# A change to a kernel

A Trainium2 kernel in Tile. Each change is traced through the code before it is run; then its result is given, and at the end why.

## The kernel

This version passes the check below. Parts that the changes do not touch are left out, as marked.

~~~python
import math
from contextlib import ExitStack
import numpy as np
import concourse.bacc as bacc
import concourse.bass as bass
import concourse.tile as tile
from concourse import mybir
from concourse.bass_utils import run_bass_kernel_spmd
F32 = mybir.dt.float32
AF = mybir.ActivationFunctionType
ALU = mybir.AluOpType
AX = mybir.AxisListType
PSUM = bass.MemoryType.PSUM
DRAM = bass.MemoryType.DRAM
P = 128
B = 4
HH = 56
TOK = HH * HH
NB = 448
NBLK = TOK // NB
# ... lines 21 to 25 left out
def bc(ap, axis, n):
    ap = ap.unsqueeze(axis)
    shape = list(ap.shape)
    shape[axis] = n
    return ap.to_broadcast(shape)
def blk(j):
    return slice(j * NB, (j + 1) * NB)
class Env:
    pass
# ... lines 35 to 62 left out
        flat = a.reshape(len(a), -1)
# ... lines 64 to 71 left out
    for n, shape, c in places:
# ... lines 73 to 81 left out
    k.nident = pool.tile([P, P], F32, name="c_nident")
    nc.vector.tensor_scalar_mul(k.nident, k.ident, -1.0)
    k.ones = pool.tile([P, P], F32, name="c_ones")
# ... lines 85 to 89 left out
    k.ones_px = pool.tile([P, P], F32, name="c_ones_px")
    nc.vector.memset(k.ones_px, 1.0 / (HH * P))
    k.eps = pool.tile([P, 1], F32, name="c_eps")
# ... lines 93 to 114 left out
def load_weights(k, pool, I, prefix, w=None, only=None, but=(), queue=None):
# ... lines 116 to 127 left out
    st = pool.tile([P, NBLK, 6], F32, tag=tag + "st", name="gn_st")
    for j in range(NBLK):
        nc.vector.bn_stats(st[:, j, :], xt[:, blk(j)])
    mv = pool.tile([P, 2], F32, tag=tag + "mv", name="gn_mv")
    nc.vector.bn_aggr(mv, st.rearrange("p a b -> p (a b)"))
    ps = psum.tile([P, 512], F32, tag="mm", name="gn_ps")
    nc.tensor.matmul(ps[:, 0:1], k.g4, mv[:, 0:1], start=True, stop=True)
    mr = pool.tile([P, 2], F32, tag=tag + "mr", name="gn_mr")
# ... lines 136 to 149 left out
    for j0 in range(0, NBLK, 4):
        js = list(range(j0, min(j0 + 4, NBLK)))
        n = 32 * len(js)
        pv = psum.tile([P, 512], F32, tag="acc", name="ln_pv")
# ... lines 154 to 157 left out
            sq = pool.tile([P, NB], F32, tag="sq", name="ln_sq", bufs=2)
# ... lines 159 to 170 left out
        k.nc.scalar.activation(out, ps, AF.Identity, bias=bias)
    else:
        k.nc.vector.tensor_scalar_add(out, ps, bias)
def copy(k, i, out, ps):
    if i % 2:
        k.nc.scalar.copy(out, ps)
    else:
        k.nc.vector.tensor_copy(out, ps)
def window_attention(k, w, xw, xf):
    nc, tc = k.nc, k.tc
    scale = 1.0 / math.sqrt(32.0)
    with ExitStack() as es:
        big = es.enter_context(tc.tile_pool(name="w_big", bufs=1))
        wk = es.enter_context(tc.tile_pool(name="w_wk", bufs=2))
        ps_s = es.enter_context(tc.tile_pool(name="w_ps_s", bufs=1, space=PSUM))
        psum = es.enter_context(tc.tile_pool(name="w_ps", bufs=2, space=PSUM))
        mr = group_norm_stats(k, wk, psum, xw, "g")
# ... lines 188 to 242 left out
    scale = 1.0 / math.sqrt(32.0)
# ... lines 244 to 249 left out
        big = es.enter_context(tc.tile_pool(name="w_big", bufs=1))
        wk = es.enter_context(tc.tile_pool(name="w_wk", bufs=2))
        psum = es.enter_context(tc.tile_pool(name="w_ps", bufs=2, space=PSUM))
        es.enter_context(tc.manual_schedule(engines={mybir.EngineType.PE, mybir.EngineType.Activation,
                                                     mybir.EngineType.DVE}))
# ... lines 255 to 269 left out
        scores, values, outs, columns = {}, {}, {}, {}
        def bank():
            return psum.tile([P, 512], F32, tag="mm", name="w_mm", bufs=4)
# ... lines 273 to 339 left out
    scale = 1.0 / math.sqrt(32.0)
    with ExitStack() as es:
        big = es.enter_context(tc.tile_pool(name="a_big", bufs=1))
        wk = es.enter_context(tc.tile_pool(name="a_wk", bufs=3))
        psum = es.enter_context(tc.tile_pool(name="a_ps", bufs=2, space=PSUM))
# ... lines 345 to 362 left out
        for c0 in range(0, NKC, 4):
# ... lines 364 to 414 left out
def fast_attention(k, w, xf):
    nc, tc = k.nc, k.tc
    scale = 1.0 / math.sqrt(32.0)
    heads = [slice(32 * h, 32 * h + 32) for h in range(4)]
    half = (slice(0, 64), slice(64, 128))
    with ExitStack() as es:
        big = es.enter_context(tc.tile_pool(name="f_big", bufs=1))
# ... lines 422 to 426 left out
        with tc.tile_pool(name="f_ln", bufs=2) as lk, tc.tile_pool(name="f_ps0", bufs=2, space=PSUM) as psum, \
# ... lines 428 to 454 left out
        wk = es.enter_context(tc.tile_pool(name="f_wk", bufs=2))
        ps = es.enter_context(tc.tile_pool(name="f_ps", bufs=1, space=PSUM))
        oT = big.tile([P, TOK], F32, name="f_oT")
        late = []
        n = 0
        def bank(turn):
            return ps.tile([P, (4, 3)[turn], 512], F32, tag="s%d" % turn, name="f_s%d" % turn)
        def slots(j, c):
            s = (96 * j + 4 * c) % RING
            return ring[:, s:s + 4, :]
        def sums(j, c, acc):
            if 0 < c < SUMMED:
                nc.vector.tensor_add(acc, slots(j, 0) if c == 1 else acc, slots(j, c))
# ... lines 468 to 493 left out
        with tc.manual_schedule(engines={mybir.EngineType.PE}):
# ... lines 495 to 533 left out
    nc.tensor.matmul(centred, k.centre, src, start=True, stop=True)
    squares[j] = pool.tile([P, centred.shape[1]], F32, tag="sq", name="n_sq")
    nc.scalar.activation(squares[j], centred, AF.Square)
def inverse_deviation(k, pool, psum, squares, bufs=2):
    nc = k.nc
    n = squares.shape[1]
    pv = psum.tile([P, 512], F32, tag="v", name="n_pv")
# ... lines 541 to 545 left out
def attention_bias(k, w, pool):
    nc = k.nc
    with k.tc.tile_pool(name="b_ps", bufs=1, space=PSUM) as psum:
        ps = psum.tile([P, 512], F32, name="b_p")
# ... lines 550 to 558 left out
        for i, (n, bias) in enumerate((("bvo", w.bo), ("fbq", w.bq), ("fbk", w.bk), ("fbv", w.bv))):
# ... lines 560 to 569 left out
    st = wk.tile([P, NBLK, 6], F32, name="i_st")
# ... lines 571 to 573 left out
    mv = wk.tile([P, 2], F32, name="i_mv")
    nc.vector.bn_aggr(mv, st.rearrange("p a b -> p (a b)"))
    ps = psum.tile([P, 512], F32, tag="mm", name="i_ps")
    nc.tensor.matmul(ps[:, 0:1], k.g4, mv[:, 0:1], start=True, stop=True)
    yield
    mr = k.mr[:, b, :]
# ... lines 580 to 588 left out
    sq = wk.tile([P, TOK], F32, name="i_sq")
    nc.scalar.activation(sq, x, AF.Square, bias=t[:, 0:1], scale=mr[:, 1:2])
    k.squares[b] = sq
    yield
def input_norms(k, x, pool, wk, psum, between):
    nc = k.nc
    k.mr = pool.tile([P, B, 2], F32, name="mr0")
    k.longest = pool.tile([1, 1], F32, name="longest")
    k.squares = {}
    tops = wk.tile([P, NBLK], F32, name="i_tops", bufs=1)
    banks = {}
    def measure(b):
        sq = k.squares.pop(b)
        for j in range(NBLK):
            n = NBLK * b + j
            q = n % 4
            if q == 0:
                banks[n // 4] = psum.tile([P, 512], F32, tag="i_len", name="i_len", bufs=3)
# ... lines 607 to 610 left out
    steps = [norm_steps(k, x[b], b, wk, psum) for b in range(B)]
    for _ in range(NBLK + 1):
# ... lines 613 to 622 left out
    for _ in between:
# ... lines 624 to 627 left out
    pt = psum.tile([P, 512], F32, tag="i_len", name="i_pt", bufs=3)
    nc.tensor.matmul(pt[0:1, :P], top, k.ident, start=True, stop=True)
    nc.vector.tensor_reduce(k.longest, pt[0:1, :P], AX.X, ALU.max)
def score_bounds(k, w, bounds, wk, psum, limits=(76.0, 64.0)):
    nc = k.nc
    ps = psum.tile([1, 2, 2, 2, P], F32, tag="z_p", name="z_p", bufs=1)
    for layer in range(2):
        for i, (wt, bias) in enumerate(((w.wq, w.bq), (w.wk, w.bk))):
            sq = wk.tile([P, P], F32, name="z_sq", bufs=4)
# ... lines 637 to 647 left out
        both = wk.tile([1, 2, 2, P], F32, name="z_both")
# ... lines 649 to 654 left out
        both, limit = bounds[layer]
# ... lines 656 to 673 left out
def mlp(k, w, xf, xw, x1, st):
    nc, tc = k.nc, k.tc
    N = 8 * WIN
    with ExitStack() as es:
        big = es.enter_context(tc.tile_pool(name="m_big", bufs=1))
        wk = es.enter_context(tc.tile_pool(name="m_wk", bufs=2))
        psum = es.enter_context(tc.tile_pool(name="m_ps", bufs=2, space=PSUM))
# ... lines 681 to 689 left out
        es.enter_context(tc.manual_schedule(engines={mybir.EngineType.PE}))
        squares = {}
# ... lines 692 to 700 left out
        for wi, ts in enumerate(parts):
# ... lines 702 to 719 left out
def edge_layer(k, w, x1, st):
# ... lines 721 to 724 left out
    with ExitStack() as es:
        big = es.enter_context(tc.tile_pool(name="e_big", bufs=1))
        wk = es.enter_context(tc.tile_pool(name="e_wk", bufs=2))
        psum = es.enter_context(tc.tile_pool(name="e_ps", bufs=2, space=PSUM))
        def bank():
            return psum.tile([P, 512], F32, tag="mm", name="e_mm")
        mr = group_norm_factors(k, wk, bank, st)
# ... lines 732 to 763 left out
        with tc.manual_schedule(engines={mybir.EngineType.PE, mybir.EngineType.Activation, mybir.EngineType.DVE}):
# ... lines 765 to 768 left out
            for j in range(NBLK):
# ... lines 770 to 772 left out
                at = {"d": 0, "p": nd}
# ... lines 774 to 797 left out
                sums = wk.tile([P, 4, NB], F32, name="e_sums")
# ... lines 799 to 817 left out
RS = np.r_[0:14, 40:56]
# ... lines 819 to 822 left out
def l2_constants():
# ... lines 824 to 843 left out
    def stacked(m):
        o = np.zeros((2, 64) + m.shape[2:])
        o[:, :56] = np.moveaxis(m, 1, 0)
        return o.reshape((P,) + m.shape[2:])
    c["fs"] = np.stack([stacked(pad(fh(RS, v)).transpose(0, 2, 1, 3).reshape(56, 2, P))
                        for v in (s, s * math.sqrt(2))], 1)
    fr = [stacked(pad(fh(RR, v))[:, 0]) for v in (s * math.sqrt(2), s)]
    c["fr"] = np.stack([fr[0], fr[1] @ sym], 1)
    v = fh(np.arange(56), 1.0 / NPIX)
    c["fx"] = stacked(v[:, 0])
    c["fv"] = np.concatenate([v, np.zeros((8,) + v.shape[1:]), v, np.zeros((8,) + v.shape[1:])])
    t = 2 * np.pi * np.outer(np.arange(56), h) / 56
# ... lines 856 to 863 stand in the diff
            m[:, 30 * ri + n] = (2 * (0 < r < 14), r not in (40, 41), 0 < r < 14, 0.5)
            if r == 42:
                m[:, 30 * ri + n] = (ri == 0, 1, 1, 1)
    c["qm"] = m.reshape(P, 4)
    m = np.zeros((2, 4, 16, 5))
    for ri in range(2):
        for n, r in enumerate((12, 13, 40, 41)):
            m[ri, n, :] = (r < 14, 0, r >= 40, 1, 2 * ri - 1)
            m[ri, n, 0, 0] *= 2
            m[ri, n, 0, 3] = 0.5
    c["qm4"] = m.reshape(P, 5)
    return {n: np.ascontiguousarray(v, f) for n, v in c.items()}
def l2_host(i):
# ... lines 877 to 900 left out
    at = [list(RS).index(r) for r in (12, 13, 40, 41)]
# ... lines 902 to 926 left out
    pv = np.stack([g["wPs"][0], g["wVs"][:, 0]])
# ... lines 928 to 943 left out
def normed_images(k, w, st, b, pools, x2d, xad, ready):
    nc = k.nc
    wk, psum = pools
    def tiny(name):
        return wk.tile([P, HH], F32, name="s_" + name)
# ... lines 949 to 962 left out
    mv = wk.tile([P, 2], F32, name="s_mv")
    nc.vector.bn_aggr(mv, rows.rearrange("p a b -> p (a b)"))
    ps = psum.tile([P, 512], F32, tag="t", name="s_pt")
    nc.tensor.matmul(ps[:, 0:1], k.g4, mv[:, 0:1], start=True, stop=True)
    half = [rows[:, :, i] for i in range(6)]
    mean, sq, d = tiny("mean"), tiny("sq"), tiny("d")
# ... lines 969 to 974 left out
    mr = wk.tile([P, 2], F32, name="s_mr")
# ... lines 976 to 1007 left out
    wk, psum = pools
    z = wk.tile([P, 33, 2 * HH], F32, name="s_z")
    xf = x.rearrange("p t h -> p (t h)")
    for t0 in range(0, HH, 14):
        ps = psum.tile([P, 512], F32, tag="row", name="s_pr")
# ... lines 1013 to 1021 left out
    for c0, c1, v in C_BLOCKS_S:
        ps = psum.tile([P, 512], F32, tag="acc", name="s_ps")
# ... lines 1024 to 1029 left out
    for ri in range(2):
# ... lines 1031 to 1033 left out
        ps = psum.tile([P, 512], F32, tag="acc", name="s_pr2")
        for i, (c0, c1, v) in enumerate(blocks):
# ... lines 1036 to 1038 left out
        for i, (c0, c1, v) in enumerate(blocks):
# ... lines 1040 to 1043 left out
    for c0 in range(0, 32, 4):
        ps = psum.tile([P, 512], F32, tag="acc", name="s_px")
# ... lines 1046 to 1050 left out
def spectra(k, w, st, x2d, xad):
# ... lines 1052 to 1055 left out
    with ExitStack() as es:
        wk = es.enter_context(tc.tile_pool(name="s_wk", bufs=2))
        psum = es.enter_context(tc.tile_pool(name="s_ps", bufs=3, space=PSUM))
        tiny = es.enter_context(tc.tile_pool(name="s_pt", bufs=1, space=PSUM))
        es.enter_context(tc.manual_schedule(engines={mybir.EngineType.PE, mybir.EngineType.Activation,
                                                     mybir.EngineType.DVE}))
# ... lines 1062 to 1064 left out
        for _ in norms[0]:
# ... lines 1066 to 1072 left out
def value_weights(k, I, w, dd):
    nc, tc = k.nc, k.tc
    with ExitStack() as es:
        wk = es.enter_context(tc.tile_pool(name="d_wk", bufs=1))
        load_weights(k, wk, I, "w2_", w, ("V", "Vrev", "P"))
        half = wk.tile([32, 2, HH], F32, name="d_half")
# ... lines 1079 to 1093 left out
        for ri in range(2):
            flat = d[:, ri].rearrange("p c r -> p (c r)")
# ... lines 1096 to 1119 left out
def attention_weights(k, I, w, st):
    nc, tc = k.nc, k.tc
    with ExitStack() as es:
        big = es.enter_context(tc.tile_pool(name="q_big", bufs=1))
        wk = es.enter_context(tc.tile_pool(name="q_wk", bufs=2))
# ... lines 1125 to 1127 left out
        g4 = big.tile([P, 2, 1, HEADS], F32, name="q_g4")
        score_weights(nc, wk, w.qk4[:, :, 0].rearrange("p x r (c h) -> p x r c h", c=1), w.qk4[:, :, 1], w.qks, k.qm4, g4)
        nc.vector.tensor_scalar_mul(g4[:, 1], g4[:, 1], k.qm4[:, 4:5])
        T = big.tile([P, B, 64], F32, name="q_T")
# ... lines 1132 to 1138 left out
        pv = big.tile([112, 16], F32, name="q_pv")
# ... lines 1140 to 1142 left out
        with tc.tile_pool(name="q_ps0", bufs=2, space=PSUM) as psum:
# ... lines 1144 to 1154 left out
        with tc.tile_pool(name="q_ps", bufs=1, space=PSUM) as psum:
            for bp in range(2):
# ... lines 1157 to 1161 left out
                def add(u, x, rows, b2, start=False, stop=False):
# ... lines 1163 to 1197 left out
        with tc.tile_pool(name="q_ps1", bufs=2, space=PSUM) as psum:
            at = st.AT.rearrange("p (i f) b t -> p b i f t", f=2)
            for b in range(B):
                for i0 in range(0, 8, 4):
                    pt = psum.tile([P, 4, P], F32, name="q_pt")
# ... lines 1203 to 1219 left out
def attend(k, st, dd, xad, xm):
    nc, tc = k.nc, k.tc
    with ExitStack() as es:
        mk = es.enter_context(tc.tile_pool(name="x_wk", bufs=1))
        dk = es.enter_context(tc.tile_pool(name="u_dk", bufs=3))
        wk = es.enter_context(tc.tile_pool(name="u_wk", bufs=2))
        psum = es.enter_context(tc.tile_pool(name="u_ps", bufs=2, space=PSUM))
# ... lines 1227 to 1229 left out
        def prepare(turn):
            if turn == len(turns):
                return
            g, n, bp = turns[turn]
            cs = slice(8 * g, 8 * g + 8)
# ... lines 1235 to 1241 left out
            bs = slice(2 * bp, 2 * bp + 2)
# ... lines 1243 to 1251 left out
        es.enter_context(tc.manual_schedule(engines={mybir.EngineType.PE, mybir.EngineType.Activation}))
        prepare(0)
        for turn, (g, n, bp) in enumerate(turns):
            cs = slice(8 * g, 8 * g + 8)
            x, px = ready.pop(turn)
            po = psum.tile([P, 512], F32, tag="acc", name="u_po")
            left = 16
            for i in (0, 1) if bp == 0 else (1, 0):
# ... lines 1260 to 1272 left out
                if left == 8:
                    prepare(turn + 1)
                    next(mixing, None)
            pc = po[:, :NB].rearrange("p (c r) -> p c r", c=8)
            re, im = st.y[:, bp, cs, 0, :], st.y[:, bp, cs, 1, :]
            if n == 1:
                nc.scalar.copy(im, pc)
            elif n == 2:
                nc.scalar.activation(re, pc, AF.Copy, scale=-1.0)
            else:
                nc.vector.tensor_add(re, re, pc)
                nc.vector.tensor_add(im, im, pc)
def attended_rows(k, st, yd):
# ... lines 1286 to 1300 stand in the diff
    parts = [(bp, w0) for bp in range(2) for w0 in range(0, P, 16)]
    loaded = {}
    def load(u):
        if u < len(parts):
            bp, w0 = parts[u]
            loaded[u] = xs = wk.tile([P, 16, HH], F32, name="x_xs", bufs=2)
            for b2, o in enumerate(halves):
                nc.scalar.dma_start(xs[o], xad[2 * bp + b2, w0:w0 + 16].rearrange("w t h -> t w h"))
    def bank():
        return psum.tile([P, 2, 512], F32, name="x_po", bufs=1)
    load(0)
    load(1)
    pn = bank()
    n = wk.tile([P, 2, 2], F32, name="x_n", bufs=1)
    nc.vector.memset(n, 0.0)
    mix = wk.tile([P, 2, HH], F32, name="x_mix", bufs=1)
    for b2, o in enumerate(halves):
        for bp in range(2):
            for i in range(2):
                nc.tensor.matmul(pn[o, 0, 2 * bp + i:2 * bp + i + 1], st.norm[0:1, 2 * bp + b2, i, :], k.ones[0:1, 0:1],
                                 start=True, stop=True)
        nc.vector.tensor_copy(n[o], pn[o, 0, :4].rearrange("p (b i) -> p b i", b=2))
    nc.vector.tensor_mul(mix, st.AbT, bc(n[:, :, 1], 2, HH))
    for o in halves:
        nc.vector.tensor_add(mix[o], mix[o], bc(k.ident[o, o], 1, 2))
    yield
# ... lines 1327 to 1335 stand in the diff
        po = bank()
        for i in range(2):
            for b2, o in enumerate(halves):
                nc.tensor.matmul(po[64 * i:64 * i + HH, b2, :NB], mix[o, bp, :],
# ... lines 1340 to 1342 left out
        for i, o in enumerate(halves):
            nc.scalar.copy(ev[o].rearrange("p b w h -> p b (w h)"), po[o, :, :NB])
            for b2 in range(2):
# ... lines 1346 to 1352 stand in the diff
        nc.vector.tensor_sub(m[:, 1, 0:1], m[:, 1, 0:1], rev[:, 1:2])
        nc.vector.tensor_scalar_mul(m[:, :, 0], m[:, :, 0], 0.5)
        nc.vector.tensor_scalar_mul(m[:, :, 1:], m[:, :, 1:], math.sqrt(2.0))
    inv = 1.0 / math.sqrt(HH + HH - 2)
    nc.vector.tensor_scalar_mul(w.W, w.W, inv)
# ... lines 1358 to 1573 stand in the diff
    nc.vector.bn_aggr(mv, st.rearrange("p a b -> p (a b)"))
    ps = bank()
    nc.tensor.matmul(ps[:, 0:1], k.g4, mv[:, 0:1], start=True, stop=True)
    mr = pool.tile([P, 2], F32, tag="mr", name="gf_mr")
    nc.vector.tensor_copy(mr[:, 0:1], ps[:, 0:1])
    t = pool.tile([P, 1], F32, tag="gt", name="gf_t")
    nc.vector.tensor_sub(t, mv[:, 0:1], mr[:, 0:1])
    nc.vector.tensor_mul(t, t, t)
    nc.vector.tensor_add(t, t, mv[:, 1:2])
    ps = bank()
    nc.tensor.matmul(ps[:, 0:1], k.g4, t, start=True, stop=True)
# ... lines 1585 to 1602 stand in the diff
    nc, tc = k.nc, k.tc
    with ExitStack() as es:
        cp = es.enter_context(tc.tile_pool(name="const", bufs=1))
# ... lines 1606 to 1612 stand in the diff
        x1w = x1p.tile([P, HH + 1, HH], F32, name="x1")
        x1 = x1w[:, :HH, :]
        dd = dp.tile([3, 4, 2, 16, NB], F32, name="dd")
        l2p = es.enter_context(tc.tile_pool(name="l2", bufs=1))
        with tc.tile_pool(name="w01", bufs=1) as wp, tc.tile_pool(name="io", bufs=1) as io:
            xw = io.tile([P, TOK], F32, name="xw")
            with ExitStack() as pre:
                xs = pre.enter_context(tc.tile_pool(name="i_x", bufs=B - 1))
                x = [xw] + [xs.tile([P, TOK], F32, name="i_x") for _ in range(B - 1)]
                w0, w1, w2 = Env(), Env(), Env()
                owners = (("const_", k), ("in_w0_", w0), ("in_w1_", w1), ("in_w2_", w2))
# ... lines 1624 to 1654 left out
            with tc.If(small_scores > 0) as small:
                for b in range(B):
                    first_layers(lambda *a: fast_windows(*a, k.mr[:, b, :]), fast_attention, I["x"][b], x2d[b],
                                 loaded=b == 0)
            with small.Else():
                with tc.For_i(0, B, 1) as b:
                    first_layers(window_attention, global_attention, I["x"][bass.ds(b, 1)].rearrange("b p t -> (b p) t"),
                                 x2d[bass.ds(b, 1)].rearrange("b p l n -> (b p) l n"))
        l3p = es.enter_context(tc.tile_pool(name="l3", bufs=1))
        load_weights(k, l3p, I, "w3_", w2)
        load_weights(k, l3p, I, "w2_", w2, only=CONV_WEIGHTS)
        st = Env()
# ... lines 1667 to 1673 stand in the diff
            with tc.tile_pool(name="sp", bufs=1) as sp:
                st.S = sp.tile([P, 2, 16, 64], F32, name="S")
                st.iS = sp.tile([P, 2, 16, 64], F32, name="iS")
                st.R = sp.tile([P, 2, 17, 64], F32, name="R")
                st.apart = dp.tile([8, 16, B, 64], F32, name="apart")
                spectra(k, w2, st, x2d, xad)
                x1s.close()
                value_weights(k, I, w2, dd)
                attention_weights(k, I, w2, st)
            ys = ExitStack()
            rp = ys.enter_context(tc.tile_pool(name="y", bufs=1, side="right"))
            st.y = rp.tile([P, 2, 32, 2, HH], F32, name="y")
# ... lines 1686 to 1692 stand in the diff
    arrays = {"in_x": window_order(i["x"])}
    for host in (l0_host, l1_host, l2_host, l3_host):
        arrays.update({"in_" + n: v for n, v in host(i).items()})
# ... lines 1696 to 1699 left out
    aps = {n: nc.dram_tensor(n, a.shape, mybir.dt.from_np(a.dtype), kind="ExternalInput").ap() for n, a in arrays.items()}
    out = nc.dram_tensor("out", (B, P, HH, HH), F32, kind="ExternalOutput").ap()
    with tile.TileContext(nc) as tc:
        k = Env()
# ... lines 1704 to 1708 left out
~~~

## The check

Each version is built for the chip and then run in the instruction-level simulator with its race detector on. The run must end, and the outputs must be finite and agree with the reference within bounds. A version can fail by a data race, a semaphore race, a deadlock, NaN or inf, wrong values, a read of memory that it has not written, or a refusal by the build. The simulator fills memory that was never written with NaN and refuses most reads of bytes that still belong to an earlier tile. Tile gives a tile its slot at its first write; tiles of one tag take their slots in the order in which the code first writes them, while other ready work may be reordered; a deadlock over slots is found when the kernel is built.

## Change 1, to the kernel above

~~~diff
--- before.py
+++ after.py
@@ -856,8 +856,8 @@
     c["gh"] = np.stack([np.concatenate([np.cos(t), -np.sin(t)]), np.concatenate([np.sin(t), np.cos(t)])], 1)
     a = 2 * np.pi * np.outer(np.arange(32), w) / 128
     ck = np.where(np.arange(32) == 0, 1.0, 2.0)[:, None]
-    c["gw"] = np.concatenate([ck * np.cos(a), -ck * np.sin(a)] * 2)
-    c["gv"] = np.concatenate([ck ** 0.5 * np.cos(a), -ck ** 0.5 * np.sin(a)] * 2)
+    c["gw"] = np.concatenate([np.stack([ck * np.cos(a), -ck * np.sin(a)], 1)] * 4)
+    c["gv"] = np.concatenate([np.stack([ck ** 0.5 * np.cos(a), -ck ** 0.5 * np.sin(a)], 1)] * 4)
     m = np.zeros((2, 64, 4))
     for ri in range(2):
         for n, r in enumerate(RS):
@@ -1286,15 +1286,15 @@
     nc, tc = k.nc, k.tc
     with tc.tile_pool(name="r_wk", bufs=1) as wk, tc.tile_pool(name="r_ps", bufs=4, space=PSUM) as psum:
         for bp in range(2):
-            yr = wk.tile([112, 2, 2, 32, 28], F32, name="r_y")
+            yr = wk.tile([112, 2, HH, 32], F32, name="r_y")
             for c0 in range(0, 32, 4):
                 pt = psum.tile([P, 4, P], F32, name="r_pt")
                 for i in range(4):
                     nc.tensor.transpose(pt[:112, i, :], st.y[:, bp, c0 + i].rearrange("p i r -> p (i r)"), k.ident)
                 for b2 in range(2):
-                    copy(k, b2, yr[:, b2, :, c0:c0 + 4, :],
-                         pt[:112, :, 64 * b2:64 * b2 + HH].rearrange("p c (t q) -> p q c t", q=2))
-            nc.sync.dma_start(yd[2 * bp:2 * bp + 2].rearrange("b p q c t -> p b q c t"), yr)
+                    copy(k, b2, yr[:, b2, :, c0:c0 + 4],
+                         pt[:112, :, 64 * b2:64 * b2 + HH].rearrange("p c t -> p t c"))
+            nc.sync.dma_start(yd[2 * bp:2 * bp + 2].rearrange("b p t c -> p b t c"), yr)
 def mix_images(k, st, wk, psum, xad, xm):
     nc = k.nc
     halves = (slice(0, HH), slice(64, 64 + HH))
@@ -1327,9 +1327,8 @@
     pm = bank()
     for b2, o in enumerate(halves):
         for bp in range(2):
-            nc.tensor.matmul(pm[0:1, b2, bp * HH:(bp + 1) * HH].rearrange("p (q t) -> p q t", q=2), n[o, bp, 0:1],
-                             mix[o, bp, :].rearrange("p (t q) -> p q t", q=2), start=True, stop=True)
-        nc.vector.tensor_scalar_mul(st.dc[:, b2::2], pm[0:1, b2, :2 * HH].rearrange("p (b q t) -> p b q t", b=2, q=2), -1.0)
+            nc.tensor.matmul(pm[0:1, b2, bp * HH:(bp + 1) * HH], n[o, bp, 0:1], mix[o, bp, :], start=True, stop=True)
+        nc.vector.tensor_scalar_mul(st.dc[:, b2::2], pm[0:1, b2, :2 * HH].rearrange("p (b t) -> p b t", b=2), -1.0)
     for u, (bp, w0) in enumerate(parts):
         yield
         xs = loaded.pop(u)
@@ -1346,7 +1345,7 @@
                 w2 = w0 + 8 * i
                 nc.scalar.dma_start(xm[2 * bp + b2, w2:w2 + 8].rearrange("w t h -> t w h"), ev[o, b2])
 CONV_WEIGHTS = ("M0", "M0rev", "M1", "M1rev", "ms", "nb")
-def conv_weights(k, w, pool):
+def conv_weights(k, w, pool, late):
     nc = k.nc
     for m, rev in ((w.M0, w.M0rev), (w.M1, w.M1rev)):
         nc.vector.tensor_add(m[:, 0, 0:1], m[:, 0, 0:1], rev[:, 0:1])
@@ -1358,216 +1357,329 @@
     w.Wr = pool.tile([P, 3, P], F32, name="Wr")
     nc.vector.tensor_scalar_mul(w.Wr, w.W, -1.0)
     nc.vector.tensor_add(w.Wr[:, 1, :], w.Wr[:, 1, :], k.ident)
-    w.bs = pool.tile([P, 1], F32, name="bs")
+    t = pool.tile([P, 10], F32, name="factors")
+    w.bs, w.bg, w.bo, w.nms, w.g12, w.g12m, w.g123, w.c1, w.ec1, w.gg = (t[:, i:i + 1] for i in range(10))
     nc.vector.tensor_scalar_mul(w.bs, w.b, inv * (HH + HH - 1))
-    w.bg = pool.tile([P, 1], F32, name="bg")
     nc.vector.tensor_mul(w.bg, w.nb[:, 2:3], w.ms[:, 0:1])
     nc.vector.tensor_add(w.bg, w.bg, w.nb[:, 3:4])
     nc.vector.tensor_add(w.bg, w.bg, w.ms[:, 1:2])
-    w.bo = pool.tile([P, 1], F32, name="bo")
     nc.vector.tensor_add(w.bo, w.nb[:, 1:2], w.nb[:, 5:6])
-    w.nms = pool.tile([P, 1], F32, name="nms")
     nc.vector.tensor_scalar_mul(w.nms, w.ms[:, 2:3], -1.0)
-def sample_output(k, w, st, b, pools, x2d, xm, yd, out):
+    nc.vector.tensor_mul(w.g12, w.ng[:, 1:2], w.ng[:, 2:3])
+    nc.vector.tensor_mul(w.g12m, w.g12, w.ms[:, 0:1])
+    nc.vector.tensor_mul(w.g123, w.g12, w.ng[:, 3:4])
+    nc.vector.tensor_mul(w.c1, w.ng[:, 1:2], w.ng[:, 1:2])
+    nc.vector.tensor_scalar_add(w.c1, w.c1, 1e-5)
+    nc.vector.tensor_scalar_mul(w.ec1, w.c1, 1e-5)
+    nc.vector.tensor_mul(w.gg, w.g12, w.g12)
+    w.slot = late.tile([P, 4, P], F32, name="slot")
+    nc.vector.tensor_copy(w.slot, bc(k.ident[:, 0::32], 2, P))
+    w.eps2 = pool.tile([P, 1], F32, name="eps2")
+    nc.vector.memset(w.eps2, 1e-10)
+def half_sample(k, w, st, b, half, whole, pools, x2d, xm, yd):
     nc = k.nc
-    big, wk, psum = pools
-    def flat(t):
-        return t.rearrange("p t h -> p (t h)")
+    wk, psum = pools
+    T, G = HH // 2, HH // 8
+    t0 = T * half
     def bank():
-        return psum.tile([P, 512], F32, tag="b", name="o_b")
+        return psum.tile([P, 512], F32, tag="b", name="o_b", bufs=2)
     def banks():
         return psum.tile([P, 2, 512], F32, tag="d", name="o_d", bufs=3)
-    def by_parity(t):
-        return t.rearrange("p (t q) -> p q t", q=2) if len(t.shape) == 2 else t.rearrange("p (t q) h -> p q t h", q=2)
-    def factor(var, gain, name):
-        r = wk.tile([P, HH], F32, tag=name, name="o_" + name)
-        nc.scalar.activation(r, var, AF.Sqrt, bias=k.eps)
-        nc.vector.reciprocal(r, r)
-        nc.vector.tensor_scalar_mul(r, r, gain)
-        return r
-    def square_sums(s2, j, t):
-        sq = wk.tile([P, 14, HH], F32, tag="sq", name="o_sq")
-        nc.scalar.activation(sq, t, AF.Square)
-        nc.vector.tensor_reduce(s2[:, 14 * j:14 * j + 14], sq, AX.X, ALU.add)
-    def over_w(s2):
-        ps = bank()
-        nc.tensor.matmul(ps[:, :HH], k.ones_px, s2, start=True, stop=True)
-        return ps[:, :HH]
-    def images(y, mat):
-        for j in range(4):
-            pv = bank()
-            for i in range(7):
-                for q in range(2):
-                    for ri in range(2):
-                        o = 64 * q + 32 * ri
-                        nc.tensor.matmul(pv[o:o + 32, i * HH:(i + 1) * HH], y[:, q, :, 7 * j + i], k.gh[:, ri, :],
-                                         start=True, stop=True)
-            v = wk.tile([P, 7 * HH], F32, tag="v", name="o_v")
-            nc.scalar.copy(v, pv[:, :7 * HH])
-            pd = banks()
-            for q in range(2):
-                o = slice(64 * q, 64 * q + 64)
-                nc.tensor.matmul(pd[:, q, :7 * HH], mat[o], v[o], start=True, stop=True)
-            yield j, slice(14 * j, 14 * j + 14), pd[:, :, :7 * HH].rearrange("p q (t h) -> p q t h", t=7)
-    def spectrum(src):
-        z = big.tile([P, 2, 32, 28], F32, tag="z", name="o_z")
-        for i, t0 in enumerate(range(0, 28, 8)):
-            n = min(8, 28 - t0)
-            ps = bank()
-            for t in range(n):
-                nc.tensor.matmul(ps[:, t * 64:(t + 1) * 64].rearrange("p (r c) -> p r c", r=2),
-                                 src[:, 2 * (t0 + t):2 * (t0 + t) + 2, :].rearrange("p t h -> p (t h)"),
-                                 k.fw[:, :, :32], start=True, stop=True)
-            nc.scalar.copy(z.rearrange("p r c t -> p (r c) t")[:, :, t0:t0 + n],
-                           ps[:, :n * 64].rearrange("p (t f) -> p f t", t=n))
+    def tile_of(shape, tag, bufs=2):
+        return wk.tile(shape, F32, tag=tag, name="o_" + tag, bufs=bufs)
+    def padded(tag):
+        t = tile_of([P, T, 64], tag, 4)
+        nc.gpsimd.memset(t[:, :, HH:], 0.0)
+        return t, t[:, :, :HH]
+    def slots(x, i):
+        return x.rearrange("p (g s) h -> p s g h", s=4)[:, 2 * i:2 * i + 2]
+    def over_h(y):
+        pv = banks()
+        for g in range(G):
+            nc.tensor.matmul(pv[:, g // 4, g % 4 * 112:g % 4 * 112 + 112],
+                             y[:, 4 * g:4 * g + 4, :].rearrange("p t c -> p (t c)"),
+                             k.gh.rearrange("p r h -> p (r h)"), start=True, stop=True)
+        return pv
+    def over_c(v, mat):
+        pd = banks(), banks()
+        for ri in range(2):
+            for s in range(4):
+                o = slice(32 * s, 32 * s + 32)
+                nc.tensor.matmul(pd[s // 2][:, s % 2, :G * HH].rearrange("p (g h) -> p g h", g=G), mat[o, ri, :],
+                                 v[o, :, ri, :], start=(ri == 0), stop=(ri == 1))
+        return [p[:, :, :G * HH].rearrange("p s (g h) -> p s g h", g=G) for p in pd]
+    def scaled(pv, f):
+        v = tile_of([P, G, 2, HH], "v", 3)
+        for g in range(G):
+            nc.scalar.activation(v[:, g].rearrange("p r h -> p (r h)"), pv[:, g // 4, g % 4 * 112:g % 4 * 112 + 112],
+                                 AF.Identity, scale=f[:, g:g + 1])
+        return v
+    def over_w(src):
+        ps = banks()
+        for t in range(T // 2):
+            nc.tensor.matmul(ps[:, t // 7, t % 7 * 64:t % 7 * 64 + 64].rearrange("p (r c) -> p r c", r=2),
+                             src[:, 2 * t:2 * t + 2, :].rearrange("p t h -> p (t h)"), k.fw[:, :, :32],
+                             start=True, stop=True)
+        z = tile_of([P, T // 2, 2, 32], "z")
+        nc.scalar.copy(z.rearrange("p t r c -> p (t r c)").rearrange("p (b x) -> p b x", b=2), ps[:, :, :NB])
         return z
     def weighted(z, m, dc=None):
-        y = big.tile([112, 2, 32, 28], F32, tag="y", name="o_y", bufs=3)
-        s2 = wk.tile([112, 2, 2, 28], F32, tag="s2y", name="o_s2y")
+        ts = []
+        for x in range(2):
+            pd = banks()
+            for ri in range(2):
+                for q in range(2):
+                    o = slice(64 * q, 64 * q + HH)
+                    nc.tensor.matmul(pd[:112, q, :NB].rearrange("p (t c) -> p t c", c=32), k.fv[o, x, ri, :], z[o, :, ri, :],
+                                     start=(ri == 0), stop=(ri == 1))
+            t = tile_of([112, T, 32], "t%d" % x)
+            p4 = pd[:112, :, :NB].rearrange("p q (t c) -> p q t c", c=32)
+            nc.vector.tensor_mul(t.rearrange("p (t q) c -> p q t c", q=2), p4, bc(bc(m[:, x, :], 1, 2), 2, T // 2))
+            if dc is not None and x == 0:
+                nc.vector.tensor_scalar_mul(dc.rearrange("p (t q) -> p q t", q=2), p4[0:1, :, :, 0], w.nms[0:1])
+            ts.append(t)
+        y = tile_of([112, T, 32], "y", 4)
+        nc.gpsimd.tensor_add(y, ts[0], ts[1])
+        return y, ts[1]
+    def sums(lhsT, sq):
+        n = sq.shape[2]
+        ps = bank()
+        for s in range(4):
+            nc.tensor.matmul(ps[32 * s:32 * s + 32, :G * n].rearrange("p (g x) -> p g x", g=G), lhsT[:, :32],
+                             sq[:, s::4, :], start=True, stop=True)
+        return ps[:, :G * n].rearrange("p (g x) -> p g x", g=G)
+    def reduced(ps, name):
+        r = tile_of([P, G], name, 4)
+        nc.vector.tensor_reduce(r, ps, AX.X, ALU.add)
+        return r
+    def root(out, var, bias=None, scale=None):
+        if scale is None:
+            nc.scalar.activation(out, var, AF.Sqrt, bias=bias)
+        else:
+            nc.scalar.activation(out, var, AF.Sqrt, bias=bias, scale=scale)
+    def everywhere(f):
+        n = f.shape[1]
+        ps = bank()
+        for s in range(4):
+            nc.tensor.matmul(ps[:, s * n * G:(s + 1) * n * G], w.slot[:, s, :], f.rearrange("p x g -> p (x g)"),
+                             start=True, stop=True)
+        return ps[:, :4 * n * G].rearrange("p (s x g) -> p s x g", s=4, x=n)
+    def by_image(ps, name, gain):
+        f = tile_of([P, T], name, 4)
+        nc.vector.tensor_scalar_mul(f.rearrange("p (g s) -> p s g", s=4), ps, gain)
+        return f
+    def squares(x_):
+        sq = tile_of([P, T, HH], "sq")
         for i in range(2):
-            cs = slice(16 * i, 16 * i + 16)
-            ts = []
-            for x in range(2):
-                pd = banks()
-                for ri in range(2):
-                    for q in range(2):
-                        o = slice(64 * q, 64 * q + HH)
-                        nc.tensor.matmul(pd[:112, q, :NB], k.fv[o, x, ri, :], z[o, ri, cs, :].rearrange("p c t -> p (c t)"),
-                                         start=(ri == 0), stop=(ri == 1))
-                t = wk.tile([112, 2, 16, 28], F32, tag="t%d" % x, name="o_t")
-                p4 = pd[:112, :, :NB].rearrange("p q (c t) -> p q c t", c=16)
-                nc.vector.tensor_mul(t, p4, bc(bc(m[:, x, cs], 1, 2), 3, 28))
-                if dc is not None and i == 0 and x == 0:
-                    nc.vector.tensor_scalar_mul(dc, pd[0:1, :, 0:28], w.nms[0:1])
-                ts.append(t)
-            nc.gpsimd.tensor_add(y[:, :, cs, :], ts[0], ts[1])
-            nc.scalar.activation(ts[1], y[:, :, cs, :], AF.Square)
-            nc.vector.tensor_reduce(s2[:, i], ts[1].rearrange("p q c t -> p q t c"), AX.X, ALU.add)
-        ps = bank()
-        for i in range(2):
-            nc.tensor.matmul(by_parity(ps[:, :HH]), k.ones[:112, :], s2[:, i], start=(i == 0), stop=(i == 1))
-        return y, ps[:, :HH]
-    def scale(y, f):
-        nc.vector.tensor_mul(y, y, bc(by_parity(f[:112]), 2, 32))
-    x = big.tile([P, HH, HH], F32, tag="x", name="o_x")
-    nc.sync.dma_start(x, x2d[b])
-    a = big.tile([P, HH + 2, HH], F32, tag="a", name="o_a")
-    a0 = a[:, 0:HH, :]
-    nc.sync.dma_start(a0, xm[b])
-    y = big.tile([112, 2, 32, 28], F32, tag="y", name="o_yh", bufs=3)
-    nc.sync.dma_start(y, yd[b])
-    nc.vector.tensor_copy(y[0:1, :, 0, :], st.dc[:, b])
-    yield
-    att = big.tile([P, HH, 64], F32, tag="t", name="o_att")
-    nc.gpsimd.memset(att[:, :, HH:], 0.0)
-    att_ = att[:, :, :HH]
-    s2 = wk.tile([P, HH], F32, tag="s2", name="o_s2")
-    for j, ts, pd in images(y, k.gw):
-        nc.vector.tensor_add(by_parity(att_[:, ts]), by_parity(a0[:, ts]), pd)
-        square_sums(s2, j, att_[:, ts])
-        if j == 1:
-            yield
-    var = wk.tile([P, HH], F32, tag="var", name="o_var")
-    nc.vector.tensor_copy(var, over_w(s2))
-    yield
-    f1 = factor(var, w.ng[:, 1:2], "f1")
-    f2 = wk.tile([P, HH], F32, tag="f2", name="o_f2")
-    nc.vector.tensor_mul(f2, f1, f1)
-    nc.vector.tensor_mul(f2, f2, var)
-    f2 = factor(f2, w.ng[:, 2:3], "f2")
-    nc.vector.tensor_mul(f2, f2, f1)
-    z = spectrum(att)
-    yield
-    y, var = weighted(z, w.M0)
-    fs = wk.tile([P, HH], F32, tag="fs", name="o_fs")
-    nc.vector.tensor_scalar_mul(fs, f2, w.ms[:, 0:1])
-    nc.vector.tensor_mul(a0, att_, bc(fs, 2, HH))
-    yield
-    f3 = wk.tile([P, HH], F32, tag="f3", name="o_f3")
-    nc.vector.tensor_mul(f3, f2, f2)
-    nc.vector.tensor_mul(f3, f3, var)
-    f3 = factor(f3, w.ng[:, 3:4], "f3")
-    nc.vector.tensor_mul(f3, f3, f2)
-    scale(y, f3)
+            nc.scalar.activation(slots(sq, i), slots(x_, i), AF.Square)
+        return sq
+    a = tile_of([P, T, HH], "a", 4)
+    nc.sync.dma_start(a, xm[b][:, t0:t0 + T, :])
+    y = tile_of([112, T, 32], "y", 4)
+    nc.sync.dma_start(y, yd[b][:, t0:t0 + T, :])
+    yield
+    nc.scalar.copy(y[0:1, :, 0], st.dc[:, b, t0:t0 + T])
+    yield
+    pv = over_h(y)
+    v = tile_of([P, G, 2, HH], "v", 3)
+    vf = v.rearrange("p g r h -> p (g r h)")
+    nc.scalar.copy(vf[:, :NB], pv[:, 0, :NB])
+    nc.scalar.copy(vf[:, NB:], pv[:, 1, :3 * 112])
+    yield
+    att, att_ = padded("t")
+    for i, pd in enumerate(over_c(v, k.gw)):
+        nc.vector.tensor_add(slots(att_, i), slots(a, i), pd)
+    yield
+    sq = squares(att_)
+    z = over_w(att)
+    yield
+    var = reduced(sums(k.ones_px, sq), "s1")
+    y, sq = weighted(z, w.M0)
+    r = tile_of([P, 2, G], "r")
+    root(r[:, 0], var, k.eps)
+    root(r[:, 1], var, w.eps2, w.c1)
+    e = tile_of([P, G], "e")
+    nc.vector.tensor_scalar(e, var, w.ec1, 1e-15, ALU.mult, ALU.add)
+    yield
+    nc.vector.reciprocal(r, r)
+    nc.scalar.activation(sq, y, AF.Square)
+    if not half:
+        whole.x = tile_of([P, HH + 2, HH], "x", 3)
+        whole.gs = tile_of([P, 8, 6], "gs", 3)
+        whole.nl = tile_of([P, HH], "nl", 3)
+        whole.na = tile_of([P, 2, HH], "na", 3)
+        nc.gpsimd.memset(whole.x[:, 0, :], 0.0)
+        nc.gpsimd.memset(whole.x[:, HH + 1, :], 0.0)
+        nc.sync.dma_start(whole.x[:, 1:HH + 1, :], x2d[b])
+    x = whole.x[:, 1 + t0:1 + t0 + T, :]
+    yield
+    ps = everywhere(r)
+    f1 = by_image(ps[:, :, 0], "f1", w.ng[:, 1:2])
+    fs = by_image(ps[:, :, 1], "fs", w.g12m)
+    var = reduced(sums(k.ones[:112], sq), "s2")
+    f = tile_of([P, G], "f")
+    nc.vector.scalar_tensor_tensor(f, var, w.gg, e, ALU.mult, ALU.add)
+    yield
+    nc.gpsimd.tensor_mul(a, att_, bc(fs, 2, HH))
+    root(f, f, 0.0)
+    pv = over_h(y)
+    yield
+    nc.vector.reciprocal(f, f)
+    nc.vector.tensor_scalar_mul(f, f, w.g123)
+    v = scaled(pv, f)
     nc.gpsimd.tensor_mul(att_, att_, bc(f1, 2, HH))
+    yield
+    for i, pd in enumerate(over_c(v, k.gv)):
+        nc.vector.tensor_add(slots(a, i), slots(a, i), pd)
+    nc.scalar.activation(x, x, AF.Identity, bias=w.bo)
+    yield
     nc.gpsimd.tensor_add(x, x, att_)
-    yield
-    g = big.tile([P, HH, 64], F32, tag="t", name="o_g")
-    nc.gpsimd.memset(g[:, :, HH:], 0.0)
-    g_ = g[:, :, :HH]
-    for j, ts, pd in images(y, k.gv):
-        nc.vector.tensor_add(by_parity(a0[:, ts]), by_parity(a0[:, ts]), pd)
-        nc.scalar.activation(g_[:, ts], a0[:, ts], AF.Gelu, bias=w.bg)
-        if j == 1:
-            yield
-    yield
-    z = spectrum(g)
-    yield
-    dc = wk.tile([1, 2, 28], F32, tag="dc", name="o_dc")
-    y, var = weighted(z, w.M1, dc)
-    yield
-    f4 = factor(var, w.ng[:, 4:5], "f4")
-    scale(y, f4)
-    nc.vector.tensor_copy(y[0:1, :, 0, :], dc)
-    yield
-    s2 = wk.tile([P, HH], F32, tag="s2", name="o_s3")
-    for j, ts, pd in images(y, k.gv):
-        for q in range(2):
-            nc.vector.scalar_tensor_tensor(by_parity(a0[:, ts])[:, q], by_parity(g_[:, ts])[:, q], w.ms[:, 2:3], pd[:, q],
-                                           ALU.mult, ALU.add)
-        square_sums(s2, j, a0[:, ts])
-        if j == 1:
-            yield
-    f5 = factor(over_w(s2), w.ng[:, 5:6], "f5")
-    yield
-    gs = wk.tile([P, NBLK, 6], F32, tag="gs", name="o_gs")
-    for j in range(NBLK):
-        tj = a0[:, 8 * j:8 * j + 8, :]
-        nc.gpsimd.tensor_mul(tj, tj, bc(f5[:, 8 * j:8 * j + 8], 2, HH))
-        nc.vector.scalar_tensor_tensor(flat(x)[:, blk(j)], flat(a0)[:, blk(j)], w.bo, flat(x)[:, blk(j)], ALU.add, ALU.add)
-        nc.vector.bn_stats(gs[:, j, :], flat(x)[:, blk(j)])
-    yield
-    mr = group_norm_factors(k, wk, bank, gs)
-    nc.vector.tensor_mul(mr[:, 0:1], mr[:, 0:1], mr[:, 1:2])
-    nc.vector.tensor_scalar_mul(mr[:, 0:1], mr[:, 0:1], -1.0)
-    nc.gpsimd.memset(a[:, 0, :], 0.0)
-    nc.gpsimd.memset(a[:, HH + 1, :], 0.0)
-    n = a[:, 1:HH + 1, :]
-    nc.scalar.activation(n, x, AF.Identity, bias=mr[:, 0:1], scale=mr[:, 1:2])
-    nl = wk.tile([P, HH + 2], F32, tag="nl", name="o_nl")
-    nc.vector.tensor_reduce(nl, a, AX.X, ALU.add)
-    na = wk.tile([P, 3, HH], F32, tag="na", name="o_na")
-    nc.vector.tensor_reduce(na[:, 1, :], n.rearrange("p l a -> p a l"), AX.X, ALU.add)
-    nc.vector.tensor_sub(na[:, 0, :], na[:, 1, :], n[:, HH - 1, :])
-    nc.vector.tensor_sub(na[:, 2, :], na[:, 1, :], n[:, 0, :])
+    g, g_ = padded("t")
+    for i in range(2):
+        nc.scalar.activation(slots(g_, i), slots(a, i), AF.Gelu, bias=w.bg)
+    yield
+    z = over_w(g)
+    yield
+    dc = tile_of([1, T], "dc")
+    y, sq = weighted(z, w.M1, dc)
+    yield
+    nc.scalar.activation(sq, y, AF.Square)
+    yield
+    f = reduced(sums(k.ones[:112], sq), "s3")
+    ps = bank()
+    for s in range(4):
+        nc.tensor.matmul(ps[32 * s:32 * s + 32, :G], k.ident[0:1, :32], dc[:, s::4], start=True, stop=True)
+    dcs = tile_of([P, G], "dcs")
+    nc.vector.tensor_copy(dcs, ps[:, :G])
+    root(f, f, k.eps)
+    yield
+    nc.vector.reciprocal(f, f)
+    nc.vector.tensor_scalar_mul(f, f, w.ng[:, 4:5])
+    v = scaled(over_h(y), f)
+    nc.gpsimd.tensor_add(v[:, :, 0, :], v[:, :, 0, :], bc(dcs, 2, HH))
+    yield
+    yield
+    for i, pd in enumerate(over_c(v, k.gv)):
+        for u in range(2):
+            nc.vector.scalar_tensor_tensor(slots(a, i)[:, u], slots(g_, i)[:, u], w.ms[:, 2:3], pd[:, u], ALU.mult, ALU.add)
+    yield
+    sq = squares(a)
+    yield
+    r = reduced(sums(k.ones_px, sq), "s4")
+    root(r, r, k.eps)
+    yield
+    nc.vector.reciprocal(r, r)
+    f5 = by_image(everywhere(r.unsqueeze(1))[:, :, 0], "f5", w.ng[:, 5:6])
+    nc.gpsimd.tensor_mul(a, a, bc(f5, 2, HH))
+    yield
+    nc.gpsimd.tensor_add(x, x, a)
+    yield
+    for i in range(4):
+        nc.vector.bn_stats(whole.gs[:, 4 * half + i, :], x[:, 7 * i:7 * i + 7, :].rearrange("p t h -> p (t h)"))
+    nc.vector.tensor_reduce(whole.nl[:, t0:t0 + T], x, AX.X, ALU.add)
+    nc.vector.tensor_reduce(whole.na[:, half], x.rearrange("p l a -> p a l"), AX.X, ALU.add)
+    yield
+def last_layer(k, w, b, whole, pools, out):
+    nc = k.nc
+    wk, psum = pools
+    x = whole.x
+    flat = x.rearrange("p l a -> p (l a)")
+    def bank():
+        return psum.tile([P, 512], F32, tag="b", name="o_b", bufs=2)
+    def banks():
+        return psum.tile([P, 2, 512], F32, tag="d", name="o_d", bufs=3)
+    def tile_of(shape, tag, bufs=2):
+        return wk.tile(shape, F32, tag=tag, name="o_" + tag, bufs=bufs)
+    mv = tile_of([P, 2], "mv")
+    nc.vector.bn_aggr(mv, whole.gs.rearrange("p a b -> p (a b)"))
+    ps = bank()
+    nc.tensor.matmul(ps[:, 0:1], k.g4, mv[:, 0:1], start=True, stop=True)
+    pn = ps[:, 8:8 + 3 * HH].rearrange("p (t a) -> p t a", t=3)
+    for t, edge in enumerate((HH, None, 1)):
+        nc.tensor.matmul(pn[:, t, :], k.ident, whole.na[:, 0, :], start=True, stop=False)
+        nc.tensor.matmul(pn[:, t, :], k.ident, whole.na[:, 1, :], start=False, stop=(edge is None))
+        if edge is not None:
+            nc.tensor.matmul(pn[:, t, :], k.nident, x[:, edge, :], start=False, stop=True)
+    yield
+    f = tile_of([P, 8], "lf")
+    m, d, v, r, c, c55, c56, kb = (f[:, i:i + 1] for i in range(8))
+    nc.vector.tensor_copy(m, ps[:, 0:1])
+    nc.vector.tensor_scalar(d, mv[:, 0:1], m, None, ALU.subtract)
+    nc.vector.tensor_scalar(v, d, d, mv[:, 1:2], ALU.mult, ALU.add)
+    pv = bank()
+    nc.tensor.matmul(pv[:, 0:1], k.g4, v, start=True, stop=True)
+    nc.scalar.activation(r, pv[:, 0:1], AF.Sqrt, bias=k.eps)
+    nl = tile_of([P, HH + 2], "nlp")
+    nc.vector.memset(nl[:, 0:1], 0.0)
+    nc.vector.memset(nl[:, HH + 1:], 0.0)
+    yield
+    nc.vector.reciprocal(r, r)
+    nc.vector.tensor_scalar(c, m, r, -1.0, ALU.mult, ALU.mult)
+    nc.vector.tensor_scalar_mul(c55, c, HH - 1.0)
+    nc.vector.tensor_scalar_mul(c56, c, float(HH))
+    nc.vector.tensor_scalar(nl[:, 1:HH + 1], whole.nl, r, c55, ALU.mult, ALU.add)
+    na = tile_of([P, 3, HH], "nap")
+    nc.vector.tensor_scalar(na[:, 0::2, :], pn[:, 0::2, :], r, c55, ALU.mult, ALU.add)
+    nc.vector.tensor_scalar(na[:, 1, :], pn[:, 1, :], r, c56, ALU.mult, ALU.add)
+    wr = tile_of([P, 3, P], "wr")
+    nc.vector.tensor_scalar_mul(wr, w.Wr, r)
+    nc.vector.tensor_scalar(kb, c, w.bs, None, ALU.add)
+    yield
     ps = bank()
     for t in range(3):
-        nc.tensor.matmul(ps[:, 0:HH], w.W[:, t, :], nl[:, t:t + HH], start=(t == 0), stop=(t == 2))
+        nc.tensor.matmul(ps[:, :HH], w.W[:, t, :], nl[:, t:t + HH], start=(t == 0), stop=(t == 2))
     for t in range(3):
         nc.tensor.matmul(ps[:, HH:2 * HH], w.W[:, t, :], na[:, t, :], start=(t == 0), stop=(t == 2))
-    s12 = wk.tile([P, 2, HH], F32, tag="s12", name="o_s12")
-    nc.vector.tensor_scalar_add(s12[:, 0, :], ps[:, 0:HH], w.bs)
+    s12 = tile_of([P, 2, HH], "s12")
+    nc.vector.tensor_scalar(s12[:, 0, :], ps[:, :HH], kb, None, ALU.add)
     nc.vector.tensor_copy(s12[:, 1, :], ps[:, HH:2 * HH])
-    o = big.tile([P, HH, HH], F32, tag="t", name="o_o")
-    nc.gpsimd.tensor_add(o, bc(s12[:, 0, :], 2, HH), bc(s12[:, 1, :], 1, HH))
-    yield
-    for j0 in range(0, NBLK, 2):
-        m = min(2, NBLK - j0)
-        pd = banks()
-        for i in range(m):
-            for t in range(3):
-                at = (j0 + i) * NB + t * HH
-                nc.tensor.matmul(pd[:, i, :NB], w.Wr[:, t, :], flat(a)[:, at:at + NB], start=(t == 0), stop=(t == 2))
-        js = slice(j0 * NB, (j0 + m) * NB)
-        oj = flat(o)[:, js]
-        o2 = oj.rearrange("p (i x) -> p i x", i=m)
-        nc.vector.tensor_add(o2, o2, pd[:, :m, :NB])
-        nc.scalar.activation(oj, oj, AF.Relu)
-        nc.gpsimd.tensor_add(oj, oj, flat(x)[:, js])
-        nc.sync.dma_start(out[b].rearrange("p l a -> p (l a)")[:, js], oj)
-        if j0 == 2:
-            yield
-    yield
+    pieces = [(j, min(16, HH - j)) for j in range(0, HH, 16)]
+    state = {}
+    for i in range(len(pieces) + 3):
+        yield
+        if i < len(pieces):
+            j, n = pieces[i]
+            pd = banks()
+            for u in range(n // 8):
+                for t in range(3):
+                    at = (j + 8 * u + t) * HH
+                    nc.tensor.matmul(pd[:, u, :NB], wr[:, t, :], flat[:, at:at + NB], start=(t == 0), stop=(t == 2))
+            o = tile_of([P, 16, HH], "o", 4)[:, :n]
+            nc.gpsimd.tensor_add(o, bc(s12[:, 0, j:j + n], 2, HH), bc(s12[:, 1, :], 1, n))
+            state[i] = o, pd[:, :n // 8, :NB]
+        if i - 1 in state:
+            o, pd = state[i - 1]
+            o2 = o.rearrange("p (u l) a -> p u (l a)", l=8)
+            nc.vector.tensor_add(o2, o2, pd)
+        if i - 2 in state:
+            o = state[i - 2][0]
+            nc.scalar.activation(o, o, AF.Relu)
+        if i - 3 in state:
+            o, (j, n) = state[i - 3][0], pieces[i - 3]
+            nc.gpsimd.tensor_add(o, o, x[:, 1 + j:1 + j + n, :])
+            nc.sync.dma_start(out[b][:, j:j + n, :], o)
+def outputs(k, w, st, x2d, xm, yd, out):
+    tc = k.tc
+    with ExitStack() as es:
+        pools = [es.enter_context(tc.tile_pool(name="o_wk", bufs=2)),
+                 es.enter_context(tc.tile_pool(name="o_ps", bufs=2, space=PSUM))]
+        es.enter_context(tc.manual_schedule(engines={mybir.EngineType.PE, mybir.EngineType.Activation,
+                                                      mybir.EngineType.DVE, mybir.EngineType.Pool}))
+        wholes = [Env() for _ in range(B)]
+        waiting = [(b, half) for b in range(B) for half in range(2)]
+        turn, live = 0, []
+        while waiting or live:
+            if waiting and turn % 7 == 0:
+                b, half = waiting.pop(0)
+                live.append((b, half, half_sample(k, w, st, b, half, wholes[b], pools, x2d, xm, yd)))
+            left = []
+            for b, half, steps in live:
+                if next(steps, 0) is None:
+                    left.append((b, half, steps))
+                elif half == 1:
+                    left.append((b, 2, last_layer(k, w, b, wholes[b], pools, out)))
+            live = left
+            turn += 1
 def group_norm_factors(k, pool, bank, st):
     nc = k.nc
     mv = pool.tile([P, 2], F32, tag="mv", name="gf_mv")
@@ -1585,18 +1697,6 @@
     nc.scalar.activation(t, ps[:, 0:1], AF.Sqrt, bias=k.eps)
     nc.vector.reciprocal(mr[:, 1:2], t)
     return mr
-def outputs(k, w, st, x2d, xm, yd, out):
-    tc = k.tc
-    with ExitStack() as es:
-        pools = [es.enter_context(tc.tile_pool(name=n, bufs=2)) for n in ("o_big", "o_wk")]
-        pools.append(es.enter_context(tc.tile_pool(name="o_ps", bufs=2, space=PSUM)))
-        samples = [sample_output(k, w, st, b, pools, x2d, xm, yd, out) for b in range(B)]
-        turn, live = 0, []
-        while samples or live:
-            if samples and turn % 10 == 0:
-                live.append(samples.pop(0))
-            live = [g for g in live if next(g, 0) is None]
-            turn += 1
 def l3_host(i):
     return {"w3_W": i["L3_conv_W"][:, :, :, 0].transpose(1, 2, 0), "w3_b": i["L3_conv_b"].reshape(P, 1)}
 def build(k, packs, I, out):
@@ -1606,7 +1706,7 @@
         dp = es.enter_context(tc.tile_pool(name="dram", bufs=1, space=DRAM))
         x2d = dp.tile([B, P, HH, HH], F32, name="x2d")
         xad = dp.tile([B, P, HH, HH], F32, name="xad")
-        yd = dp.tile([B, 112, 2, 32, 28], F32, name="yd")
+        yd = dp.tile([B, 112, HH, 32], F32, name="yd")
         xm = dp.tile([B, P, HH, HH], F32, name="xm")
         x1s = ExitStack()
         x1p = x1s.enter_context(tc.tile_pool(name="x1p", bufs=1, side="right"))
@@ -1667,7 +1767,7 @@
         st.x1, st.last = x1w, B - 1
         st.norm = l3p.tile([P, B, 2, HH], F32, name="norm")
         st.AbT = l3p.tile([P, 2, HH], F32, name="AbT")
-        st.dc = l3p.tile([1, B, 2, 28], F32, name="dc")
+        st.dc = l3p.tile([1, B, HH], F32, name="dc")
         with tc.tile_pool(name="xh", bufs=1) as xp:
             st.xh = xp.tile([112, B, 2, 32, HH], F32, name="xh")
             st.AT = xp.tile([112, 16, B, 64], F32, name="AT")
@@ -1686,7 +1786,7 @@
             attend(k, st, dd, xad, xm)
         attended_rows(k, st, yd)
         ys.close()
-        conv_weights(k, w2, l2p)
+        conv_weights(k, w2, l2p, es.enter_context(tc.tile_pool(name="slot", bufs=1)))
         outputs(k, w2, st, x2d, xm, yd, out)
 def kernel(**inputs):
     i = {n: np.asarray(v) for n, v in inputs.items()}
~~~

### Trace

1. Hunks in order.
- `gw`, `gv`: from [128,128] to [128,2,128], four copies of a 32-row block.
- `yr`, `yd`: become [112,..,56,32] in plain t order.
- `pm`, `st.dc`: parity split removed, `dc` is [1,B,56].
- `conv_weights`: a `factors` tile, `slot` [P,4,P] in a new pool, `eps2`.
- `sample_output` is replaced by `half_sample` (T=28, G=7) and `last_layer`; PSUM tags `b` (2×1 bank) and `d` (3×2 banks), 8 banks in all.
- `outputs`: a generator starts every 7 turns; manual schedule on PE, ACT, DVE, Pool.

2. Layouts. `over_h` takes `y[:, 4g:4g+4, :]` as a [112,128] stationary operand, so output partition 32s+c belongs to image 4g+s. g=0..3 fill bank 0 to column 448, g=4..6 fill bank 1 to 336; the two copies into `vf` cover 448+336=784=7·112. `over_c` writes slot s to `pd[s // 2][:, s % 2]`, and `slots(x, i)` selects s=2i,2i+1 of "(g s)". They agree. `over_w` writes 14 pairs, 7·64=448 per bank; pair t, partition half q is image 2t+q, and `weighted` undoes this with "(t q) c -> q t c". `y[0:1, :, 0]` takes `st.dc[:, b, t0:t0 + T]`, now in the same plain order as `yd`.

3. Do row tiles share a bank? The Trainium skill (PSUM — Partial Sum Buffer) states that different row tiles must not write one bank at once. `over_c` gives rows 0, 32, 64, 96 four separate banks; `weighted` gives rows 0 and 64 banks q=0,1. `sums` and the `dcs` matmuls differ only in column tile. Each `over_c` bank holds one group (ri=0 start, ri=1 stop). In `last_layer` the groups `pn[:, t]` run one after another, so a later `start` clears bits only of finished groups.

4. Step numbers. `half_sample`: 0 loads, 2 `over_h`, 3 `over_c`, 4 `over_w`, 5 `weighted`, 6 `whole`, 7 `everywhere`, 8 `pv = over_h`, 9 `scaled`, 10 `over_c`, 11 Gelu, 12 `over_w`, 13 `weighted`, 15 `dcs`, 16 `scaled(over_h)`, 17 empty, 18 `over_c`, 19 squares, 21 `f5`, 22 add, 23 stats, 24 end. `last_layer` runs 25 to 35, with i=0 at 29. In one turn, steps of equal residue mod 7 run, oldest first.

5. Can `d` need four slots? `over_c` needs two together, since the ri=1 writes to `pd[0]` follow the first write of `pd[1]` on PE.
- Residue 1: 29 holds pd0, 8 holds `pv`: 2.
- Residue 2: 30 takes pd1 (3) and frees pd0; 16 takes and frees one; 9 frees `pv`; 2 is transient.
- Residue 3: 31 swaps pd1 for pd2; 10, then 3, each take two: 3.
- Residue 4: 32 holds pd3; 18 takes two: 3. Step 33 frees pd3.
The peak is 3 of 3. For `b`: the `ps` of 25 lives to 27; steps 26 and 5 each take the second slot and read it at once.

6. SBUF tags against bufs. `a` lives 0–22: steps 0, 7, 14, 21 make 4 of 4. `y` lives 0–2, 5–8, 13–16: 3 of 4. `t` lives 3–11 and 11–18: at most 4 at residue 4. `v` at 16, 9, 2 makes 3 of 3, the step-18 one freed earlier. `z` 4–5, 12–13; `t1` 5–7, 13–15; `sq` 4–5, 19–20: 2 of 2 each. `x` lives from 6 to 7+35=42 and a new one comes every 14 turns: the fourth arrives at 48. `o` reaches 4 of 4 at i=3. Every release precedes the waiting write in program order, so no cycle forms.

7. Written before read? `whole.x` rows 0 and 57 are memset, rows 1–56 loaded at step 6 of half 0; half 1 first takes it seven turns later. The last conv read is j=48, t=2: 50·56+448=3248=58·56, in bounds. `padded` zeroes columns 56–63. `gs` gets 8 rows of 392 elements. The last piece (n=8) writes and reads only `o[:, :8]` and `pd[:, :1]`. `nl` ends are memset at step 26.

8. Factors, with eps taken as the 1e-5 of the new constants (the value of `k.eps` is left out). Old f2 = g1·g2/√(g1²·var+eps·(var+eps)) = g12/√(c1·var+1e-10), which is `r[:, 1]` times `g12`. Old f3 = g123/√(gg·var2+eps·(c1·var+1e-10)), and `e` = ec1·var+1e-15 supplies the second term. `sums` puts image 4g+s on partitions 32s–32s+31, where `scaled` needs it; a per-image scale commutes with `over_h`. `slot[p,s,m]` = `ident[p,32s]` spreads partition 32s everywhere. `bo` is added once, at step 10.

9. The second DC term was an overwrite of `y[0:1, :, 0, :]` and is now an addition. `k.ident[0:1, :32]` puts `dc` on partition 32s only (c=0); row 0 of `gh` is cos 0=1 for ri=0 and sin 0=0 for ri=1, so adding to `v[:, :, 0, :]` is the right image of it. Equality needs that entry of `y` to be zero; the host lines forming `M1` are left out. The old variance summed this entry before overwriting it, which is consistent with a zero.

10. `nl` uses `c55` where the old sum over 56 columns gives 56c. With n=r·x+c, `wr` applied to raw padded `x` omits Σ Wr[t]·c on valid rows, which is −Σ W[t]·c + c. The first part turns 56c into 55c in `nl`, whose ends stay zero; the second is `kb = c + bs`. The count is resolved. For `na`, edge `HH` is padded row 56 (image row 55) and edge 1 is row 0, with 55c, 56c, 55c as before.

11. Operands. GpSimd touches only SBUF. Each DVE instruction has at most one PSUM tensor input. Operand starts are 0/32/64/96, which the Trainium skill (TensorE: Matmul & The Clock Gate) allows as tile positions. All matmul outputs are at most 448 columns within one bank.

12. Space per partition in `o_wk`: a 25088, y 14336, t 28672, v 9408, z 7168, t0/t1 14336, sq 12544, x 38976, o 14336, wr 3072, small tags about 8000: about 176000 bytes against about 145000 before, plus 2048 for `slot`. About 34 KiB of 208 remain for `const`, `l2`, `l3`, whose sizes are left out; the total cannot be formed.

13. No printed line leads to a fault. The riskiest new access is the double `banks()` of `over_c` beside a held `pd`; `v = scaled(pv, f)` at step 9 frees `pv` a turn before, which keeps `d` at three. The open points are SBUF space (a refusal) and the zero DC entry of `M1` (wrong values), both resting on unprinted lines. The forecast is a pass.

Verdict before the run: it passes the check (chance of passing: 66 in 100).

### Result

The version passed the check. It also gave the right result on a Trainium2 chip.

## Why change 1 passed

A near version failed with a data race:

~~~text
PsumBankConflict: PSUM bank conflict (core 0): PE WRITE(o_b_34162) and the earlier PE WRITE(o_b_34162) both use PSUM bank 7, partitions 0-31, and nothing orders them: the earlier instruction is PE instruction #16730 and engine PE is only synchronized with PE instructions through #16729. PSUM collision: two Tensor Engine matmuls from different row tiles (stationary operands at SBUF partitions 0 and 32, tiling mode 32x128) write the same PSUM bank quadrant (partitions 0-127 and 0-127) without ordering. The PE array runs different row tiles of one tiling mode concurrently; on trn2 this is NRT error 1004 (PSUM_COLLISION) at 4 or more fp32 columns per matmul and silently wrong sums at 1-2 columns [cut]
~~~

From that version to this one:

~~~diff
--- before.py
+++ after.py
@@ -1346,5 +1346,5 @@
                 nc.scalar.dma_start(xm[2 * bp + b2, w2:w2 + 8].rearrange("w t h -> t w h"), ev[o, b2])
 CONV_WEIGHTS = ("M0", "M0rev", "M1", "M1rev", "ms", "nb")
-def conv_weights(k, w, pool):
+def conv_weights(k, w, pool, late):
     nc = k.nc
     for m, rev in ((w.M0, w.M0rev), (w.M1, w.M1rev)):
@@ -1373,4 +1373,6 @@
     nc.vector.tensor_scalar_mul(w.ec1, w.c1, 1e-5)
     nc.vector.tensor_mul(w.gg, w.g12, w.g12)
+    w.slot = late.tile([P, 4, P], F32, name="slot")
+    nc.vector.tensor_copy(w.slot, bc(k.ident[:, 0::32], 2, P))
     w.eps2 = pool.tile([P, 1], F32, name="eps2")
     nc.vector.memset(w.eps2, 1e-10)
@@ -1460,6 +1462,6 @@
         ps = bank()
         for s in range(4):
-            nc.tensor.matmul(ps[:, s * n * G:(s + 1) * n * G], k.ones[32 * s:32 * s + 1, :],
-                             f[32 * s:32 * s + 1].rearrange("p x g -> p (x g)"), start=True, stop=True)
+            nc.tensor.matmul(ps[:, s * n * G:(s + 1) * n * G], w.slot[:, s, :], f.rearrange("p x g -> p (x g)"),
+                             start=True, stop=True)
         return ps[:, :4 * n * G].rearrange("p (s x g) -> p s x g", s=4, x=n)
     def by_image(ps, name, gain):
@@ -1785,5 +1787,5 @@
         attended_rows(k, st, yd)
         ys.close()
-        conv_weights(k, w2, l2p)
+        conv_weights(k, w2, l2p, es.enter_context(tc.tile_pool(name="slot", bufs=1)))
         outputs(k, w2, st, x2d, xm, yd, out)
 def kernel(**inputs):
~~~

The weakest place is `everywhere`, where four matmuls write disjoint columns of one `b` bank. The near version selected each slot by partition, with `k.ones[32 * s:32 * s + 1, :]` and `f[32 * s:32 * s + 1]`, so the stationary operands started at partitions 0, 32, 64 and 96: four row tiles, each writing all 128 partitions of the bank. The message names two PE writes to an `o_b` tile in bank 7, with stationary operands at partitions 0 and 32 in mode 32x128; these are s=0 and s=1 of that loop, the only place where a stationary operand at partition 32 writes an `o_b` tile.

The rule is in the message and in the Trainium skill (PSUM — Partial Sum Buffer): different row tiles of one tiling mode run together and must not write one bank × quadrant unordered; disjoint columns do not help. The skill measures error 1004 from 4 fp32 columns; these matmuls write n·G = 14 or 7. The near version on a chip: not run.

This version uses `w.slot[:, s, :]` with the whole of `f`. All four matmuls start at partition 0 and span 128 rows, so no row tiles differ. `bc(k.ident[:, 0::32], 2, P)` is one only on partition 32s, so the value is unchanged. `over_c` keeps its four row tiles but gives each a bank through `pd[s // 2][:, s % 2]`.

The trace in hindsight. Step 3 applied the deciding rule, but skipped `everywhere`; step 8 checked `slot` only for its value. Step 5 counted the peak of `d` correctly, at three slots of two banks.

Step 6, "`z` 4–5, 12–13; `t1` 5–7, 13–15; `sq` 4–5, 19–20: 2 of 2 each", holds on a recount: the two lifetimes of `t1` fall on residues 5, 6, 0 and 6, 0, 1, so its peak is 2.

Steps 8, 9 and 12 rested on left-out lines (`k.eps`, the `M1` host code, pool sizes). The pass settles SBUF space, and shows the DC addition agrees within bounds.

To carry over. When a change selects partitions by slicing matmul operands at 0, 32, 64, 96, list every such loop and check that matmuls from different row tiles of one tiling mode do not write one PSUM bank × quadrant unordered. Where all 128 rows of the other operand are written and finite, a selector matrix spanning all 128 rows from partition 0 gives the same selection without row tiles.
